# A change to a kernel

A Trainium2 kernel in raw Bass. Each change is traced through the code before it is run; then its result is given, and at the end why.

## The inputs

From the reference program:

~~~python
kernel_name = 'mk_hybrid_d1_jaxref_r4_762c19'
~~~

The reference program's inputs, by name, type and shape:

~~~text
L0_attn_a_x: float32 [8, 512, 256]
L0_attn_a_W_in: float32 [256, 1160]
L0_attn_a_W_out: float32 [512, 256]
L0_attn_a_dt_bias: float32 [8]
L0_attn_a_A_log: float32 [8]
L0_attn_a_D_skip: float32 [8]
L0_attn_a_norm_weight: float32 [512]
L0_attn_b_Wq: float32 [256, 256]
L0_attn_b_Wk: float32 [256, 256]
L0_attn_b_Wv: float32 [256, 256]
L0_attn_b_Wb: float32 [256, 8]
L0_attn_b_ln_w: float32 [256]
L0_attn_b_ln_b: float32 [256]
L0_ffn_w1_w: float32 [1024, 256]
L0_ffn_w1_s: float32 [1024]
L0_ffn_w2_w: float32 [1024, 256]
L0_ffn_w2_s: float32 [1024]
L0_ffn_h1_w: float32 [1024, 1024]
L0_ffn_h1_s: float32 [1024]
L0_ffn_h2_w: float32 [1024, 1024]
L0_ffn_h2_s: float32 [1024]
L0_ffn_w3_w: float32 [256, 1024]
L0_ffn_w3_s: float32 [256]
~~~

## The kernel

This version passes the check below. Parts that the changes do not touch are left out, as marked.

~~~python
from contextlib import ExitStack
import concourse.bass as bass
from concourse import mybir
F32 = mybir.dt.float32
F32R = mybir.dt.float32r
BF16 = mybir.dt.bfloat16
ALU = mybir.AluOpType
ACT = mybir.ActivationFunctionType
AX = mybir.AxisListType
P = 128
B, L, D = 8, 512, 256
NT = L // P
SLOTS = 3
EPS = 1e-5
H, HP, N = 8, 64, 64
DI = H * HP
PAIRS = 16
W_IN = 2 * DI + 2 * N + H
DH, HD = 8, 32
BLK = 32
NB = P // BLK
G = 2
W_QKVB = 3 * D + DH
HID = 1024
KT = HID // P
TOK = 256
UNITS = L // TOK
SLICES = KT + KT // 2 + KT // 2 + 1 + 1
HSLICES = KT + KT // 2 + KT // 2
SSM_STEPS = 8
D1_STEPS, SUB_STEPS, D2_STEPS = 5, BLK - 1, 2 * NB + 1
SUB0 = D1_STEPS * NT
D20 = SUB0 + SUB_STEPS + 2
U_AHEAD, WT_AHEAD = 3, 5
TAIL = 1.0
UNIT = [(1, 1.0)] * KT + [(0.5, 2.0)] * (2 * KT) + [(1, 0.5)] + [(0.5, 2.0)] * 2
D2_END = D20 + D2_STEPS * NT
SSM_END = SSM_STEPS * NT
# ... lines 39 to 52 left out
def shares(d1, inverse, gap, d2):
    return ([v * d1 / (11.8 * NT) for v in (2.8, 4, 2, 2, 1)] * NT + [inverse / 10]
            + [inverse * 0.9 / (SUB_STEPS - 1)] * (SUB_STEPS - 1) + [gap / 2] * 2 + [d2 / (D2_STEPS * NT)] * (D2_STEPS * NT))
def ssm_shares(whole):
    return [v * whole / (24.6 * NT) for v in (1, 5.9, 8.7, 3, 2, 3, 1, 0)] * NT
FIRST_PLAN = spread(ssm_shares(89), UNITS)
PEEL_PLAN = spread(shares(45, 15, 4, 20) + ssm_shares(49.5), 3)
BODY_PLAN = spread(shares(57, 22, 5, 25) + ssm_shares(69), 4)
LATE_PLAN = spread(shares(57, 22, 5, 49.5), 3)
LAST_PLAN = spread(shares(45, 12, 3, 29), 2)
PI = 3.141592653589793
TWO_PI_HI = 6.28125
TWO_PI_LO = 2 * PI - TWO_PI_HI
MAGIC = 1.5 * 2.0 ** 23
PI_SAFE = 3.1415925
FAR = 30000.0
class Signal:
    def __init__(self, handle, per_batch, credit=0):
        self.handle, self.per_batch, self.credit = handle, per_batch, credit
    def at(self, b, n):
        return b * self.per_batch + (n + self.credit)
class Own:
    def __init__(self, eng, sem):
        self.eng, self.sem, self.n = eng, sem, 0
    def restart(self):
        self.eng.sem_clear(self.sem)
        self.n = 0
    def __call__(self, ins):
        self.n += 1
        ins.then_inc(self.sem, 1)
        self.eng.wait_ge(self.sem, self.n)
class Steps:
    def __init__(self, steps):
        self.steps = steps
        self.next = next(steps, None)
    def before(self, position):
        while self.next is not None and self.next < position:
            self.next = next(self.steps, None)
def joined(*stages):
    base = 0
    for stage, first, count in stages:
        for position in stage:
            yield base + position - first
        base += count
def window(attention, ffn, plan):
    att, mlp, done = Steps(attention), Steps(ffn), 0
    for step, slices in enumerate(plan):
        att.before(step + 1)
        done += slices
        mlp.before(done)
    mlp.before(done + 1)
def alone(stage):
    for _ in stage:
        pass
def bcast(ap, axis, n):
    shape = list(ap.unsqueeze(axis).shape)
    shape[axis] = n
    return ap.unsqueeze(axis).broadcast_to(shape)
def hybrid_kernel(nc, x_in, w_in, w_out, dt_bias, a_log, d_skip, norm_w, wqkvb, ln_w, ln_b,
                  w1, w1s, w2, w2s, h1, h1s, h2, h2s, w3, w3s, a_scr, t_scr, out):
    with ExitStack() as ctx:
        def sb(name, shape, dt=F32):
            return ctx.enter_context(nc.sbuf_tensor(name, shape, dt))
        def sem(name):
            return ctx.enter_context(nc.semaphore(name))
# ... lines 118 to 136 left out
        ident = sb("ident", [P, P])
# ... lines 138 to 145 left out
        pool_pad = sb("pool_pad", [P, 1])
# ... lines 147 to 170 left out
        with ExitStack() as ssm:
            def sa(name, shape, dt=F32):
                return ssm.enter_context(nc.sbuf_tensor(name, shape, dt))
# ... lines 174 to 210 left out
        with ExitStack() as dl:
            def sd(name, shape, dt=F32):
                return dl.enter_context(nc.sbuf_tensor(name, shape, dt))
            xnd = sd("xnd", [P, D])
            xTd = sd("xTd", [P, 2, P])
            uw = sd("uw", [P, NT, DH, 2, HD])
            pc = sd("pc", [P, NT, DH, BLK])
            qT = sd("qT", [P, NT, G, P])
            kn = sd("kn", [P, NT, DH, HD])
            ti = sd("ti", [P, BLK, BLK])
            srow = sd("srow", [P, DH])
            rn = sd("rn", [P, DH])
            dbst = sd("dbst", [P, 6])
            dmv = sd("dmv", [P, 2])
            dve_ = sd("dve_", [P, 1])
            drs = sd("drs", [P, 1])
            with ExitStack() as d1:
                def s1_(name, shape):
                    return d1.enter_context(nc.sbuf_tensor(name, shape, F32))
                q_sb = s1_("q_sb", [P, D])
                k_sb = s1_("k_sb", [P, DH, HD])
                sig = s1_("sig", [P, D + DH])
                beta = sig[:, D:]
                ksq = s1_("ksq", [P, DH, HD])
                kT = s1_("kT", [P, G, P])
                kqpad = s1_("kqpad", [P, 2, 4, P])
                bmask = ksq
                amv = q_sb[:].rearrange("p (h i) -> p h i", h=DH)
            with ExitStack() as d2:
                def s2_(name, shape):
                    return d2.enter_context(nc.sbuf_tensor(name, shape, F32))
                au = s2_("au", [P, BLK, BLK])
                prod = s2_("prod", [P, BLK * BLK // 4])
            with ExitStack() as d3:
                def s3_(name, shape):
                    return d3.enter_context(nc.sbuf_tensor(name, shape, F32))
                tbd = s3_("tbd", [P, DH, P])
                pbd = s3_("pbd", [P, DH, P])
                uT = s3_("uT", [P, G, P])
                tif = ti[:].rearrange("p j i -> p (j i)")
                u_sb = [s3_("u_sb", [P, DH, HD])[:], tif[:, 0:D].rearrange("p (h d) -> p h d", h=DH)]
                wT = [s3_("wT", [P, G, P])[:], tif[:, D:2 * D].rearrange("p (g n) -> p g n", g=G)]
                sbd = xTd
                on = xnd
        F = [ctx.enter_context(nc.psum_tensor(f"F{i}", [P, 512], F32)) for i in range(4)]
        Q = [ctx.enter_context(nc.psum_tensor(f"Q{i}", [P, 512], F32)) for i in range(4)]
        w_dma = sem("w_dma")
        wd_dma = sem("wd_dma")
        wr_dma = sem("wr_dma")
        dve_own, act_own, pool_own = sem("dve_own"), sem("act_own"), sem("pool_own")
        pool_gate = sem("pool_gate")
        pe_gate = sem("pe_gate")
        const_done = sem("const_done")
# ... lines 264 to 327 left out
        d_padA = Signal(sem("d_padA"), NT)
        d_padV = Signal(sem("d_padV"), NT)
        d_pad2A = Signal(sem("d_pad2A"), NT)
        d_pad2V = Signal(sem("d_pad2V"), NT)
        d_gram = Signal(sem("d_gram"), 2 * NT)
        d_am = Signal(sem("d_am"), NT)
        d_pc = Signal(sem("d_pc"), NT)
        d_ast = Signal(sem("d_ast"), NT * NB * 16)
        d_aun = Signal(sem("d_aun"), 16)
        d_inv = Signal(sem("d_inv"), 1)
        d_tst = Signal(sem("d_tst"), 16)
        d_tbd = Signal(sem("d_tbd"), NT * NB * 16)
        d_pbd = Signal(sem("d_pbd"), NT)
        d_uwp = Signal(sem("d_uwp"), NT)
        d_uwc = Signal(sem("d_uwc"), NT)
        d_uTp = Signal(sem("d_uTp"), NT)
        d_ur = Signal(sem("d_ur"), NT)
        d_ws = Signal(sem("d_ws"), NT * NB)
        d_u = Signal(sem("d_u"), NT * NB)
        d_sp = Signal(sem("d_sp"), NT * NB)
        d_s = Signal(sem("d_s"), NT * NB)
        d_o = Signal(sem("d_o"), NT)
        d_ost = Signal(sem("d_ost"), NT)
        d_ors = Signal(sem("d_ors"), NT)
        d_done = Signal(sem("d_done"), NT)
        x_v = x_in.rearrange("(b t p) d -> p b t d", p=P, t=NT)
        o_v = out.rearrange("(b t p) d -> p b t d", p=P, t=NT)
        a_store = a_scr.rearrange("t c h i j -> t c i h j")
        a_load = a_scr.rearrange("t c h i j -> (t c h) (i j)")
        t_store = t_scr.rearrange("t c h j i -> (t c h) (j i)")
        t_load = t_scr.rearrange("t c h j i -> t c j h i")
        def uw_step(t):
            return D20 + D2_STEPS * (t - 1) + U_AHEAD if t else D20 - 2
        def wt_step(t):
            return D20 + D2_STEPS * (t - 1) + WT_AHEAD if t else D20 - 1
        def ws_rows(c, g):
            r = BLK * ((c + 1 + g) % 4)
            return slice(r, r + BLK)
        block = ctx.enter_context(nc.Block())
        def ffn_dst(j):
            if j < KT:
                return hA_hi[:, j:j + 1, :], hA_lo[:, j:j + 1, :], 1
            if j < KT + KT // 2:
                k = 2 * (j - KT)
                return hB_hi[:, k:k + 2, :], hB_lo[:, k:k + 2, :], 2
            k = 2 * (j - KT - KT // 2)
            return hA_hi[:, k:k + 2, :], hA_lo[:, k:k + 2, :], 2
        XT_SLICE, W3_SLICE = HSLICES, HSLICES + 1
        def bank_of(s):
            return F[(s + 1) % 4]
        @block.sync
        def _(sp):
# ... lines 380 to 388 left out
            def x_dram(ap, b):
                return ap[:, b] if isinstance(b, int) else ap[:, bass.ds(b, 1)].squeeze(1)
            def x_slot(b):
                return x_sb[:, b % SLOTS] if isinstance(b, int) else x_sb[:, bass.ds(sp.snap(b % SLOTS), 1)].squeeze(1)
            def load(b):
                sp.dma_start(x_slot(b), x_dram(x_v, b)).then_inc(x_loaded.handle, 16)
            def store(b):
                sp.wait_ge(x_final.handle, x_final.at(b, 1))
                sp.dma_start(x_dram(o_v, b), x_slot(b)).then_inc(x_stored.handle, 16)
            def delta(b, late=None):
                for t in range(NT):
                    sp.wait_ge(d_am.handle, d_am.at(b, t + 1))
                    for c in range(NB):
                        sp.dma_start(a_store[t, c], amv[BLK * c:BLK * (c + 1)]).then_inc(d_ast.handle, 16)
                sp.wait_ge(d_ast.handle, d_ast.at(b, NT * NB * 16))
                sp.dma_start(au[:].rearrange("p i j -> p (i j)"), a_load).then_inc(d_aun.handle, 16)
                sp.wait_ge(d_inv.handle, d_inv.at(b, 1))
# ... lines 406 to 408 left out
                for t in range(NT):
                    if t:
                        sp.wait_ge(d_uwp.handle, d_uwp.at(b, t))
                    for c in range(NB):
                        sp.dma_start(tbd[BLK * c:BLK * (c + 1), :, BLK * c:BLK * (c + 1)],
                                     t_load[t, c]).then_inc(d_tbd.handle, 16)
                    if t == 0 and late is not None:
                        late()
            sp.wait_ge(x_loaded.handle, 16)
# ... lines 418 to 422 left out
                def next_batch():
                    store(b - 2)
                    sp.wait_ge(x_loaded.handle, x_loaded.at(b, 16))
                    sp.wait_ge(x_stored.handle, x_stored.at(b - 2, 16))
                    load(b + 1)
# ... lines 428 to 434 left out
        def _(pool):
# ... lines 436 to 438 left out
            def select(out_, in_, pattern, op, fill, mult, base=0):
                own(pool.affine_select(out=out_, in_=in_, pattern=pattern, compare_op=op, fill=fill,
                                       base=base, channel_multiplier=mult))
# ... lines 442 to 463 left out
            def rsqrt(ready, value, dst, var, src, done):
                pool.wait_ge(ready.handle, value)
                pool.sem_inc(pool_gate, 1)
                own(pool.tensor_scalar(var, src, EPS, None, ALU.add))
                pool.tensor_tensor(dst, var, neg_half[:, 0:dst.shape[1]], ALU.pow).then_inc(done.handle, 1)
            def rsqrt_delta(b, u):
                s = slice(2 * u, 2 * u + 2)
                rsqrt(d_stats, d_stats.at(b, u + 1), drstd[:, s], in_ve[:, s], in_mv[:, s, 1], d_rstd)
            def rsqrt_ssm(b):
                rsqrt(a_stats, a_stats.at(b, 1), rstd[:], ve[:], mv[:, :, 1], a_rstd)
            def rsqrt_ffn(p, u, half):
                s = slice(2 * u, 2 * u + 2)
                rsqrt(f_stats, f_stats.at(p, u + 1), frstd2[:, half, s], fve[:, s], fmv2[:, half, s, 1], f_rstd)
            def ffn(p, b, final, units=range(UNITS)):
                for u in units:
                    for j in range(HSLICES):
# ... lines 480 to 486 left out
                        pool.tensor_tensor(lo, hid[:, n % 2, 0:w, :], hi.bitcast(F32),
                                           ALU.subtract).then_inc(f_lo.handle, 1)
                    yield u * SLICES + W3_SLICE + TAIL
                    if not final:
                        rsqrt_delta(b, u)
            def ssm_stage(b, p):
                yield 0
                own(pool.memset(hst[:], 0.0))
                own(pool.memset(phase[:], 0.0))
                pool.sem_inc(a_clear.handle, 1)
                for t in range(NT):
                    yield SSM_STEPS * t + 2
                    pool.wait_ge(a_zx.handle, a_zx.at(b, t + 1))
                    pool.wait_ge(a_sumc.handle, a_sumc.at(b, t + 1))
                    pool.tensor_tensor(xdt[:], xs[:], bcast(dta[:, 0, :], 2, HP), ALU.mult)
                    pool.tensor_tensor(xD[:], xs[:], bcast(d_row[:], 2, HP), ALU.mult)
                    pool.wait_ge(a_dec.handle, a_dec.at(b, t + 1))
                    own(pool.tensor_tensor(wrow[:], decays[:, 2, :], dta[:, 0, :], ALU.mult))
                    pool.tensor_tensor(wx[:], xs[:], bcast(wrow[:], 2, HP), ALU.mult).then_inc(a_wx.handle, 1)
                    yield SSM_STEPS * t + 5
                    pool.wait_ge(a_ysq.handle, a_ysq.at(b, t + 1))
                    pool.sem_inc(pool_gate, 1)
                    own(pool.tensor_scalar(yve[:], yss[:], 1.0 / DI, EPS, ALU.mult, ALU.add))
                    pool.tensor_tensor(yrstd[:], yve[:], neg_half[:, 0:1], ALU.pow).then_inc(a_yr.handle, 1)
                    yield SSM_STEPS * t + 7
                    if t % 2:
                        rsqrt_ffn(p, t // 2, 0)
            def delta_stage(b, p, next_ssm=True):
                yield 0
                own(pool.memset(kqpad[:], 0.0))
                own(pool.memset(ti[:], 0.0))
                own(pool.affine_select(out=ti[:], in_=ti[:], pattern=[[1, BLK], [-1, BLK]],
                                       compare_op=ALU.not_equal, fill=1.0, base=0, channel_multiplier=0))
                pool.sem_inc(d_clear.handle, 1)
                for t in range(NT):
                    yield D1_STEPS * t + 1
                    pool.wait_ge(d_ss.handle, d_ss.at(b, t + 1))
                    pool.tensor_tensor(rn[:], srow[:], neg_half[:], ALU.pow).then_inc(d_rn.handle, 1)
                    pool.wait_ge(d_beta.handle, d_beta.at(b, t + 1))
                    pool.tensor_tensor(bmask[:], bcast(smask[:], 1, DH), bcast(beta, 2, BLK),
                                       ALU.mult).then_inc(d_bm.handle, 1)
                yield SUB0 + SUB_STEPS - 1
                pool.wait_ge(d_inv.handle, d_inv.at(b, 1))
                pool.sem_inc(pool_gate, 1)
                own(pool.memset(tbd[:], 0.0))
                own(pool.memset(sbd[:], 0.0))
                own(pool.memset(pbd[:], 0.0))
                pool.sem_inc(d_clear.handle, 1)
                for t in range(NT):
                    yield D20 + D2_STEPS * t
                    if t:
                        pool.wait_ge(d_o.handle, d_o.at(b, t))
                        pool.sem_inc(pool_gate, 1)
                    own(pool.memset(pool_pad[:], 0.0))
                    for c in range(NB):
                        s = slice(BLK * c, BLK * (c + 1))
                        own(pool.tensor_copy(pbd[s, :, s], pc[s, t]))
                    pool.sem_inc(d_pbd.handle, 1)
                    if t == 2:
                        rsqrt_ffn(p, 0, 1)
                    yield D20 + D2_STEPS * t + D2_STEPS - 1
                    if t == NT - 1 and next_ssm:
                        rsqrt_ssm(b + 2)
                    rsqrt(d_ost, d_ost.at(b, t + 1), drs[:], dve_[:], dmv[:, 1:2], d_ors)
                rsqrt_ffn(p, 1, 1)
            own.restart()
            rsqrt_ssm(0)
            alone(ssm_stage(0, 0))
            rsqrt_ssm(1)
            window(ssm_stage(1, 1), ffn(0, 0, False), FIRST_PLAN)
            def attention(b):
                return joined((delta_stage(b - 1, 2 * b), 0, D2_END), (ssm_stage(b + 1, 2 * b + 1), 0, SSM_END))
            def fresh(b):
                return [(ffn(2 * b - 1, b, False), 0, 2 * SLICES), (ffn(2 * b, b - 1, True, units=(0,)), 0, SLICES)]
            def rest(b):
                return (ffn(2 * b - 2, b - 2, True, units=(1,)), SLICES, SLICES)
# ... lines 563 to 567 left out
            b = B - 1
            window(delta_stage(b - 1, 2 * b, False), joined(rest(b), (ffn(2 * b - 1, b, False), 0, 2 * SLICES)), LATE_PLAN)
            window(delta_stage(b, 2 * b + 1, False), ffn(2 * b, b - 1, True), LAST_PLAN)
            alone(ffn(2 * b + 1, b, True))
        @block.scalar
        def _(act):
# ... lines 574 to 578 left out
            def xt_high(p, s):
                act.wait_ge(f_ps.handle, f_ps.at(p, s + 1))
                act.copy(xf_hi[:].rearrange("p t k n -> p (t k n)"), bank_of(s)[:]).then_inc(f_xhi.handle, 1)
            def ffn(p, b, more=True, units=range(UNITS)):
                for u in units:
                    s0 = u * SLICES
                    for j in range(HSLICES):
# ... lines 586 to 597 left out
                        own(act.activation(hid[:, n % 2, 1, :], ps[:, TOK:2 * TOK], ACT.Gelu,
                                           scale=scales[:, k + 1:k + 2]))
                        act.sem_inc(f_freeA.handle, 1)
                        act.copy(ffn_dst(j)[0], hid[:, n % 2]).then_inc(f_hiA.handle, 1)
                    yield s0 + XT_SLICE + TAIL
                    if u + 1 < UNITS or more:
                        xt_high(p, s0 + XT_SLICE)
            def ssm_stage(b, p):
                for t in range(NT):
                    yield SSM_STEPS * t
                    act.wait_ge(a_xTp.handle, a_xTp.at(b, t + 1))
                    act.copy(xT[:].rearrange("p k n -> p (k n)"), Q[0][:, 0:D]).then_inc(a_xT.handle, 1)
                    yield SSM_STEPS * t + 1
                    nc.scalar.preload_act_table_set("natural_log_exp_and_others")
                    act.wait_ge(a_dtv.handle, a_dtv.at(b, t + 1))
                    own(act.activation(dtab[:], dtv[:], ACT.Abs))
                    own(act.activation(dte[:], dtab[:], ACT.Exp, scale=-1.0))
                    act.activation(dtl[:], dte[:], ACT.Ln, bias=1.0).then_inc(a_soft.handle, 1)
                    act.copy(bc[:].rearrange("p k n -> p (k n)"), Q[3][:, 0:2 * N])
                    act.copy(xs[:].rearrange("p k n -> p (k n)"), Q[2][:])
                    own(act.activation(sz[:], Q[1][:], ACT.Silu))
                    act.sem_inc(a_zx.handle, 1)
                    act.copy(hat[:, :, :, 2 * PAIRS:N], bcast(bc[:, :, 2 * PAIRS:N], 2, H)).then_inc(a_flat.handle, 1)
                    yield SSM_STEPS * t + 2
                    act.wait_ge(a_ang.handle, a_ang.at(b, t + 1))
                    own(act.activation(anga[:], angr[:], ACT.Abs))
                    act.activation(sinT[:], angr[:], ACT.Sin)
                    act.activation(cosT[:], anga[:], ACT.Sin, scale=-1.0, bias=half_pi[:]).then_inc(a_trig.handle, 1)
                    nc.scalar.preload_act_table_set("natural_log_exp_and_others")
                    act.activation(decays[:].rearrange("p k h -> p (k h)"), sums[:, 16:40], ACT.Exp,
                                   scale=-1.0).then_inc(a_dec.handle, 1)
                    act.wait_ge(a_segp.handle, a_segp.at(b, t + 1))
                    act.activation(seg[:, 0:4, :].rearrange("p h t -> p (h t)"), Q[1][:], ACT.Exp, scale=-1.0)
                    act.activation(seg[:, 4:8, :].rearrange("p h t -> p (h t)"), Q[2][:], ACT.Exp,
                                   scale=-1.0).then_inc(a_exp.handle, 1)
                    yield SSM_STEPS * t + 3
                    act.wait_ge(a_hatT.handle, a_hatT.at(b, t + 1))
                    act.copy(bT[:].rearrange("p k n -> p (k n)"), Q[3][:]).then_inc(a_bT.handle, 1)
                    yield SSM_STEPS * t + 5
                    act.wait_ge(a_yv.handle, a_yv.at(b, t + 1))
                    act.activation(yT[:].rearrange("p k n -> p (k n)"), y[:].rearrange("p h d -> p (h d)"),
                                   ACT.Square, accum_out=yss[:]).then_inc(a_ysq.handle, 1)
                    yield SSM_STEPS * t + 6
                    act.wait_ge(a_ysq.handle, a_ysq.at(b, t + 1))
                    act.wait_ge(a_yTp.handle, a_yTp.at(b, t + 1))
                    act.copy(yT[:].rearrange("p k n -> p (k n)"), Q[3][:]).then_inc(a_yT.handle, 1)
            def pads(g, t):
                for h in range(2):
                    s = slice(HD * h, HD * (h + 1))
                    act.copy(kqpad[s, 0, h, :], kT[s, g])
                    last = act.copy(kqpad[s, 1, h, :], qT[s, t, g])
                return last
            def delta_stage(b, p, next_ssm=True):
                for t in range(NT):
                    yield D1_STEPS * t
                    act.wait_ge(d_xTp.handle, d_xTp.at(b, t + 1))
                    act.copy(xTd[:].rearrange("p k n -> p (k n)"), Q[0][:, 0:D]).then_inc(d_xT.handle, 1)
                    yield D1_STEPS * t + 1
                    act.wait_ge(d_proj.handle, d_proj.at(b, t + 1))
                    act.activation(ksq[:].rearrange("p h d -> p (h d)"), Q[1][:, D:2 * D], ACT.Square)
                    act.copy(k_sb[:].rearrange("p h d -> p (h d)"), Q[1][:, D:2 * D])
                    act.activation(sig[:], Q[2][:, 0:D + DH], ACT.Tanh, scale=0.5).then_inc(d_qkv.handle, 1)
                    if t:
                        act.wait_ge(d_ast.handle, d_ast.at(b, t * NB * 16))
                    act.copy(q_sb[:], Q[1][:, 0:D]).then_inc(d_q.handle, 1)
                    yield D1_STEPS * t + 2
                    act.wait_ge(d_kqT.handle, d_kqT.at(b, t + 1))
                    act.copy(qT[:, t].rearrange("p g n -> p (g n)"), Q[3][:, 0:D])
                    own(act.copy(kT[:].rearrange("p g n -> p (g n)"), Q[3][:, D:2 * D]))
                    act.sem_inc(d_kqc.handle, 1)
                    pads(0, t).then_inc(d_padA.handle, 1)
                    yield D1_STEPS * t + 3
                    act.wait_ge(d_gram.handle, d_gram.at(b, 2 * t + 1))
                    pads(1, t).then_inc(d_pad2A.handle, 1)
                for t in range(NT):
                    yield uw_step(t)
                    act.wait_ge(d_uwp.handle, d_uwp.at(b, t + 1))
                    act.copy(wT[t % 2].rearrange("p g n -> p (g n)"), Q[1][:, 0:D])
                    act.copy(uT[:].rearrange("p g n -> p (g n)"), Q[1][:, D:2 * D]).then_inc(d_uwc.handle, 1)
                    yield wt_step(t)
                    act.wait_ge(d_uTp.handle, d_uTp.at(b, t + 1))
                    act.copy(u_sb[t % 2].rearrange("p h d -> p (h d)"), Q[1][:, 0:D]).then_inc(d_ur.handle, 1)
            own.restart()
            alone(ssm_stage(0, 0))
            xt_high(0, -1)
            window(ssm_stage(1, 1), ffn(0, 0), FIRST_PLAN)
            def attention(b):
                return joined((delta_stage(b - 1, 2 * b), 0, D2_END), (ssm_stage(b + 1, 2 * b + 1), 0, SSM_END))
            def fresh(b):
                return [(ffn(2 * b - 1, b), 0, 2 * SLICES), (ffn(2 * b, b - 1, units=(0,)), 0, SLICES)]
            def rest(b):
                return (ffn(2 * b - 2, b - 2, units=(1,)), SLICES, SLICES)
            window(attention(1), joined(*fresh(1)), PEEL_PLAN)
            with act.Fori(2, B - 1) as b:
                own.restart()
                window(attention(b), joined(rest(b), *fresh(b)), BODY_PLAN)
            own.restart()
            b = B - 1
            window(delta_stage(b - 1, 2 * b, False), joined(rest(b), (ffn(2 * b - 1, b), 0, 2 * SLICES)), LATE_PLAN)
            window(delta_stage(b, 2 * b + 1, False), ffn(2 * b, b - 1), LAST_PLAN)
            alone(ffn(2 * b + 1, b, False))
        @block.vector
        def _(dve):
# ... lines 701 to 707 left out
            def x_slot(b):
                if isinstance(b, int):
                    return x_sb[:, b % SLOTS]
                return x_sb[:, bass.ds(dve.snap(b % SLOTS), 1)].squeeze(1)
            def ssm_stats(b):
                dve.wait_ge(x_loaded.handle, x_loaded.at(b, 16))
                x = x_slot(b)
                for t in range(NT):
                    last = dve.bn_stats(bst[:, t, :], x[:, t, :])
                own(last)
                for t in range(NT):
                    last = dve.bn_aggr(mv[:, t, :], bst[:, t, :])
                last.then_inc(a_stats.handle, 1)
            def unit_stats(x, t, means, done):
                for i in range(2):
                    last = dve.bn_stats(fbst[:, i, :], x[:, t + i, :])
                own(last)
                for i in range(2):
                    last = dve.bn_aggr(means[:, t + i, :], fbst[:, i, :])
                last.then_inc(done.handle, 1)
            def normed(dst, x, t, mean, dev):
                return dve.tensor_scalar(dst, x[:, t, :], mean[:, t, 0:1], dev[:, t:t + 1],
                                         ALU.subtract, ALU.mult)
            def first_ssm(b):
                dve.wait_ge(a_rstd.handle, a_rstd.at(b, 1))
                normed(xn[:], x_slot(b), 0, mv, rstd).then_inc(a_xn.handle, 1)
            def first_delta(b):
                dve.wait_ge(d_rstd.handle, d_rstd.at(b, UNITS))
                normed(xnd[:], x_slot(b), 0, in_mv, drstd).then_inc(d_xn.handle, 1)
            def norm_unit(p, x, u, half):
                dve.wait_ge(f_rstd.handle, f_rstd.at(p, u + 1))
                normed(xnf[:, 0, :], x, 2 * u, fmv2[:, half], frstd2[:, half])
                normed(xnf[:, 1, :], x, 2 * u + 1, fmv2[:, half], frstd2[:, half]).then_inc(f_xn.handle, 1)
            def xt_low(p, s, p_to, u):
                dve.wait_ge(f_xhi.handle, f_xhi.at(p_to, u + 1))
                dve.tensor_tensor(xf_lo[:].rearrange("p t k n -> p (t k n)"), bank_of(s)[:],
                                  xf_hi[:].rearrange("p t k n -> p (t k n)").bitcast(F32),
                                  ALU.subtract).then_inc(f_xlo.handle, 1)
                dve.wait_ge(f_xlo.handle, f_xlo.at(p_to, u + 1))
                dve.sem_inc(f_freeV.handle, 1)
# ... lines 748 to 788 left out
            def ssm_stage(b, p, next_delta=None):
                yield 0
                x = x_slot(b)
                for t in range(NT):
# ... lines 793 to 826 left out
                    dve.tensor_tensor(rot[:, :, :, 0], r1, r2, ALU.add)
                    dve.tensor_tensor(rot[:, :, :, 1], r3, r4, ALU.subtract).then_inc(a_hat.handle, 1)
                    yield SSM_STEPS * t + 3
                    dve.wait_ge(a_hatT.handle, a_hatT.at(b, t + 1))
# ... lines 831 to 859 left out
                    own(dve.scalar_tensor_tensor(x[:, t, :], Q[2][:, 0:D], yrstd[:], x[:, t, :],
                                                 ALU.mult, ALU.add))
                    dve.sem_inc(a_res.handle, 1)
                    if t % 2:
                        unit_stats(x, t - 1, fmv2[:, 0], f_stats)
                if next_delta is not None:
                    first_delta(next_delta)
            def pads(g, t):
                for h in range(2, 4):
                    s = slice(HD * h, HD * (h + 1))
                    dve.tensor_copy(kqpad[s, 0, h, :], kT[s, g])
                    last = dve.tensor_copy(kqpad[s, 1, h, :], qT[s, t, g])
                return last
            def delta_stage(b, p, next_ssm=True):
                yield 0
                x = x_slot(b)
                for t in range(NT):
# ... lines 877 to 883 left out
                    own(dve.tensor_scalar(sig[:], sig[:], 0.5, 0.5, ALU.mult, ALU.add))
                    dve.sem_inc(d_beta.handle, 1)
                    own(dve.tensor_tensor(sig[:, 0:D], Q[2][:, 0:D], sig[:, 0:D], ALU.mult))
                    dve.tensor_tensor(uw[:, t, :, 0, :], sig[:, 0:D].rearrange("p (h d) -> p h d", h=DH),
                                      bcast(beta, 2, HD), ALU.mult)
                    dve.wait_ge(d_rn.handle, d_rn.at(b, t + 1))
                    own(dve.tensor_tensor(kn[:, t], k_sb[:], bcast(rn[:], 2, HD), ALU.mult))
                    dve.sem_inc(d_kn.handle, 1)
                    dve.tensor_tensor(uw[:, t, :, 1, :], kn[:, t], bcast(beta, 2, HD), ALU.mult)
                    if t + 1 < NT:
                        normed(xnd[:], x, t + 1, in_mv, drstd).then_inc(d_xn.handle, 1)
# ... lines 895 to 904 left out
                    dve.tensor_tensor(amv.rearrange("p (g h) i -> p g h i", g=G), gram[:, 0],
                                      bmask[:].rearrange("p (g h) i -> p g h i", g=G),
                                      ALU.mult).then_inc(d_am.handle, 1)
                    own(dve.tensor_tensor(pc[:, t].rearrange("p (g h) i -> p g h i", g=G), gram[:, 1],
                                          umask[:].unsqueeze(1).unsqueeze(1).broadcast_to([P, G, 4, BLK]), ALU.mult))
                    dve.sem_inc(d_pc.handle, 1)
                for j in range(BLK - 1):
                    yield SUB0 + j
                    if j == 0:
                        dve.wait_ge(d_aun.handle, d_aun.at(b, 16))
                    below = BLK - 1 - j
                    pr = prod[:, 0:(j + 1) * below].rearrange("p (c i) -> p c i", c=j + 1)
                    rest = ti[:, 0:j + 1, j + 1:BLK]
                    own(dve.tensor_tensor(pr, bcast(ti[:, 0:j + 1, j], 2, below),
                                          bcast(au[:, j + 1:BLK, j], 1, j + 1), ALU.mult))
                    own(dve.tensor_tensor(rest, rest, pr, ALU.subtract))
                dve.sem_inc(d_inv.handle, 1)
                def normed_o(t):
                    dve.wait_ge(d_ors.handle, d_ors.at(b, t + 1))
                    own(dve.tensor_scalar(on[:], Q[2][:, 0:D], dmv[:, 0:1], drs[:], ALU.subtract, ALU.mult))
                    dve.sem_inc(d_done.handle, 1)
                    own(dve.tensor_tensor(on[:], on[:], lnw_row[:], ALU.mult))
                    own(dve.tensor_tensor(on[:], on[:], lnb_row[:], ALU.add))
                    own(dve.tensor_tensor(x[:, t, :], x[:, t, :], on[:], ALU.add))
                    if t % 2:
                        unit_stats(x, t - 1, fmv2[:, 1], f_stats)
                for t in range(NT):
                    for c in range(NB):
                        n = t * NB + c
                        s = slice(BLK * c, BLK * (c + 1))
                        yield D20 + D2_STEPS * t + 2 * c
                        if c == 0:
                            if t == 0:
                                dve.wait_ge(d_clear.handle, d_clear.at(b, 2))
                            dve.wait_ge(d_ur.handle, d_ur.at(b, t + 1))
                        dve.wait_ge(d_ws.handle, d_ws.at(b, n + 1))
                        for g in range(G):
                            us = u_sb[t % 2][s, 4 * g:4 * g + 4].rearrange("p h d -> p (h d)")
                            last = dve.scalar_tensor_tensor(us, Q[0][ws_rows(c, g), g * P:(g + 1) * P], -1.0, us,
                                                            ALU.mult, ALU.add)
                        last.then_inc(d_u.handle, 1)
                        if c == 0 and t:
                            normed_o(t - 1)
                        yield D20 + D2_STEPS * t + 2 * c + 1
                        dve.wait_ge(d_sp.handle, d_sp.at(b, n + 1))
                        dve.tensor_tensor(sbd[:].rearrange("p g (h d) -> p g h d", h=4),
                                          bcast(Q[3][:, 0:G * HD].rearrange("p (g d) -> p g d", g=G), 2, 4),
                                          bcast(bcast(bdmask[:], 2, HD), 1, G), ALU.mult).then_inc(d_s.handle, 1)
                    yield D20 + D2_STEPS * t + D2_STEPS - 1
                    if t == NT - 1 and next_ssm:
                        ssm_stats(b + 2)
                    dve.wait_ge(d_o.handle, d_o.at(b, t + 1))
                    own(dve.bn_stats(dbst[:], Q[2][:, 0:D]))
                    dve.bn_aggr(dmv[:], dbst[:]).then_inc(d_ost.handle, 1)
                normed_o(NT - 1)
                if next_ssm:
                    first_ssm(b + 2)
            own.restart()
            ssm_stats(0)
            first_ssm(0)
            alone(ssm_stage(0, 0))
            ssm_stats(1)
            first_ssm(1)
            norm_unit(0, x_slot(0), 0, 0)
            xt_low(0, -1, 0, 0)
            window(ssm_stage(1, 1), ffn(0, 0, False, 1), FIRST_PLAN)
            first_delta(0)
            def attention(b):
                return joined((delta_stage(b - 1, 2 * b), 0, D2_END), (ssm_stage(b + 1, 2 * b + 1, b), 0, SSM_END))
            def fresh(b):
                return [(ffn(2 * b - 1, b, False, b - 1, 1), 0, 2 * SLICES),
                        (ffn(2 * b, b - 1, True, units=(0,)), 0, SLICES)]
            def rest(b):
                return (ffn(2 * b - 2, b - 2, True, b, 0, units=(1,)), SLICES, SLICES)
# ... lines 979 to 983 left out
            b = B - 1
            window(delta_stage(b - 1, 2 * b, False),
                   joined(rest(b), (ffn(2 * b - 1, b, False, b - 1, 1), 0, 2 * SLICES)), LATE_PLAN)
            first_delta(b)
            window(delta_stage(b, 2 * b + 1, False), ffn(2 * b, b - 1, True, b, 1), LAST_PLAN)
            alone(ffn(2 * b + 1, b, True))
        @block.tensor
        def _(pe):
# ... lines 992 to 1008 left out
            def xt(p, s, p_to, u):
                pe.wait_ge(f_xn.handle, f_xn.at(p_to, u + 1))
                ps = bank(p, s)
                for t in range(2):
                    for k in range(2):
                        o = (2 * t + k) * P
                        last = pe.transpose(ps[:, o:o + P], xnf[:, t, k * P:(k + 1) * P], ident[:])
                last.then_inc(f_ps.handle, 1)
            def ffn(p, b, more=True, units=range(UNITS)):
# ... lines 1018 to 1069 left out
            def ssm_stage(b, p):
                for t in range(NT):
# ... lines 1072 to 1124 left out
                    for h in range(H):
                        e, hp = h % 2, h // 2
                        r = slice(64 * e, 64 * e + 64)
                        pe.matmul(Q[2 * e][:, hp * HP:(hp + 1) * HP], cT[r, hp, :], hst[r, hp, :],
                                  start=True, stop=True)
# ... lines 1130 to 1136 left out
                    for k in range(4):
                        last = pe.transpose(Q[3][:, k * P:(k + 1) * P],
                                            y[:, 2 * k:2 * k + 2, :].rearrange("p h d -> p (h d)"), ident[:])
                    last.then_inc(a_yTp.handle, 1)
                    yield SSM_STEPS * t + 7
# ... lines 1142 to 1145 left out
            def delta_stage(b, p, next_ssm=True):
                for t in range(NT):
                    yield D1_STEPS * t
                    pe.wait_ge(d_xn.handle, d_xn.at(b, t + 1))
                    for k in range(2):
                        last = pe.transpose(Q[0][:, k * P:(k + 1) * P], xnd[:, k * P:(k + 1) * P], ident[:])
                    last.then_inc(d_xTp.handle, 1)
                    yield D1_STEPS * t + 1
# ... lines 1154 to 1165 left out
                    for i, src in enumerate((q_sb[:], knf)):
                        for g in range(G):
                            o = (2 * i + g) * P
                            last = pe.transpose(Q[3][:, o:o + P], src[:, g * P:(g + 1) * P], ident[:])
                    last.then_inc(d_kqT.handle, 1)
                    for g in range(G):
                        yield D1_STEPS * t + 3 + g
                        padA, padV = ((d_padA, d_padV), (d_pad2A, d_pad2V))[g]
                        pe.wait_ge(padA.handle, padA.at(b, t + 1))
                        pe.wait_ge(padV.handle, padV.at(b, t + 1))
                        for c in range(NB):
                            s = slice(BLK * c, BLK * (c + 1))
                            last = pe.matmul(Q[1][s, g * 256:(g + 1) * 256].rearrange("p (k i) -> p k i", k=8),
                                             kT[:, g, s], kqpad[:, :, :, s].rearrange("p k h i -> p (k h) i"),
                                             start=True, stop=True)
                        last.then_inc(d_gram.handle, 1)
                def form_uw(t):
                    pe.wait_ge(d_tbd.handle, d_tbd.at(b, (t + 1) * NB * 16))
                    if t:
                        pe.wait_ge(d_ur.handle, d_ur.at(b, t))
                    for i in range(2):
                        for h in range(DH):
                            r = slice(HD * (h % 4), HD * (h % 4 + 1))
                            o = (2 * i + h // 4) * P
                            last = pe.matmul(Q[1][r, o:o + P], uw[:, t, h, 1 - i, :], tbd[:, h, :],
                                             start=True, stop=True)
                    last.then_inc(d_uwp.handle, 1)
                def transpose_u(t):
                    pe.wait_ge(d_uwc.handle, d_uwc.at(b, t + 1))
                    for g in range(G):
                        last = pe.transpose(Q[1][:, g * P:(g + 1) * P], uT[:, g, :], ident[:])
                    last.then_inc(d_uTp.handle, 1)
                def query(t, c):
                    s = slice(BLK * c, BLK * (c + 1))
                    for g in range(G):
                        pe.matmul(Q[2][s, g * P:(g + 1) * P], qT[:, t, g, s], sbd[:, g, :],
                                  start=(g == 0), stop=False, skip_group_check=True)
                yield uw_step(0)
                form_uw(0)
                yield wt_step(0)
                transpose_u(0)
                for t in range(NT):
                    for c in range(NB):
                        n = t * NB + c
                        s = slice(BLK * c, BLK * (c + 1))
                        step = D20 + D2_STEPS * t + 2 * c
                        yield step
                        if c == 0:
                            pe.wait_ge(d_ur.handle, d_ur.at(b, t + 1))
                        if n:
                            pe.wait_ge(d_s.handle, d_s.at(b, n))
                        for g in range(G):
                            last = pe.matmul(Q[0][ws_rows(c, g), g * P:(g + 1) * P], wT[t % 2][:, g, s], sbd[:, g, :],
                                             start=True, stop=True)
                        last.then_inc(d_ws.handle, 1)
                        if c:
                            query(t, c)
                        yield step + 1
                        if c == 0:
                            if t:
                                pe.wait_ge(d_done.handle, d_done.at(b, t))
                            query(t, c)
                        pe.wait_ge(d_u.handle, d_u.at(b, n + 1))
                        pe.sem_inc(pe_gate, 1)
                        for h in range(DH):
                            r = slice(HD * (h % 4), HD * (h % 4 + 1))
                            g = h // 4
                            last = pe.matmul(Q[3][r, g * HD:(g + 1) * HD], kn[s, t, h, :], u_sb[t % 2][s, h, :],
                                             start=(n == 0 and g == 0), stop=(n == NT * NB - 1),
                                             skip_group_check=True)
                        last.then_inc(d_sp.handle, 1)
                        if t + 1 < NT:
                            if step + 1 == uw_step(t + 1):
                                form_uw(t + 1)
                            if step + 1 == wt_step(t + 1):
                                transpose_u(t + 1)
                    yield D20 + D2_STEPS * t + D2_STEPS - 1
                    pe.wait_ge(d_pbd.handle, d_pbd.at(b, t + 1))
                    for h in range(DH):
                        last = pe.matmul(Q[2][:, h * HD:(h + 1) * HD], pbd[:, h, :], u_sb[t % 2][:, h, :],
                                         start=False, stop=True, skip_group_check=True)
                    last.then_inc(d_o.handle, 1)
            alone(ssm_stage(0, 0))
            xt(0, -1, 0, 0)
            pe.wait_ge(wr_dma, 16 * 5)
            pe.wait_ge(wd_dma, 16)
            window(ssm_stage(1, 1), ffn(0, 0), FIRST_PLAN)
            def attention(b):
                return joined((delta_stage(b - 1, 2 * b), 0, D2_END), (ssm_stage(b + 1, 2 * b + 1), 0, SSM_END))
            def fresh(b):
                return [(ffn(2 * b - 1, b), 0, 2 * SLICES), (ffn(2 * b, b - 1, units=(0,)), 0, SLICES)]
            def rest(b):
                return (ffn(2 * b - 2, b - 2, units=(1,)), SLICES, SLICES)
# ... lines 1259 to 1261 left out
            b = B - 1
            window(delta_stage(b - 1, 2 * b, False), joined(rest(b), (ffn(2 * b - 1, b), 0, 2 * SLICES)), LATE_PLAN)
            window(delta_stage(b, 2 * b + 1, False), ffn(2 * b, b - 1), LAST_PLAN)
            alone(ffn(2 * b + 1, b, False))
def kernel(**inputs):
    import numpy as np
# ... lines 1268 to 1270 left out
    def flat(v):
        return np.ascontiguousarray(v)
    def column(v, k):
        return flat(v.reshape(k, P).T)
# ... lines 1275 to 1295 left out
    }
    nc = bacc.Bacc("TRN2", target_bir_lowering=False, num_devices=1)
    args = [nc.dram_tensor(f"{k}_dram", v.shape, F32, kind="ExternalInput").ap() for k, v in arrays.items()]
    a_scr = nc.dram_tensor("a_scr", (NT, NB, DH, BLK, BLK), F32, kind="Internal").ap()
    t_scr = nc.dram_tensor("t_scr", (NT, NB, DH, BLK, BLK), F32, kind="Internal").ap()
    out = nc.dram_tensor("out_dram", (B * L, D), F32, kind="ExternalOutput").ap()
# ... lines 1302 to 1305 left out
~~~

## The check

Each version is built for the chip and then run in the instruction-level simulator with its race detector on. The run must end, and the outputs must be finite and agree with the reference within bounds. A version can fail by a data race, a semaphore race, a deadlock, NaN or inf, wrong values, a read of memory that it has not written, or a refusal by the build. The simulator fills memory that was never written with NaN and refuses most reads of bytes that still belong to an earlier tile.

## Change 1, to the kernel above

~~~diff
--- before.py
+++ after.py
@@ -245,7 +245,7 @@
                 def s3_(name, shape):
                     return d3.enter_context(nc.sbuf_tensor(name, shape, F32))
                 tbd = s3_("tbd", [P, DH, P])
-                pbd = s3_("pbd", [P, DH, P])
+                oT = s3_("oT", [P, G, P])
                 uT = s3_("uT", [P, G, P])
                 tif = ti[:].rearrange("p j i -> p (j i)")
                 u_sb = [s3_("u_sb", [P, DH, HD])[:], tif[:, 0:D].rearrange("p (h d) -> p h d", h=DH)]
@@ -337,7 +337,8 @@
         d_inv = Signal(sem("d_inv"), 1)
         d_tst = Signal(sem("d_tst"), 16)
         d_tbd = Signal(sem("d_tbd"), NT * NB * 16)
-        d_pbd = Signal(sem("d_pbd"), NT)
+        d_oTp = Signal(sem("d_oTp"), NT)
+        d_oT = Signal(sem("d_oT"), NT)
         d_uwp = Signal(sem("d_uwp"), NT)
         d_uwc = Signal(sem("d_uwc"), NT)
         d_uTp = Signal(sem("d_uTp"), NT)
@@ -360,6 +361,8 @@
             return D20 + D2_STEPS * (t - 1) + U_AHEAD if t else D20 - 2
         def wt_step(t):
             return D20 + D2_STEPS * (t - 1) + WT_AHEAD if t else D20 - 1
+        def ot_step(t):
+            return D20 + D2_STEPS * t + 2 * NB - 1
         def ws_rows(c, g):
             r = BLK * ((c + 1 + g) % 4)
             return slice(r, r + BLK)
@@ -530,18 +533,9 @@
                 pool.sem_inc(pool_gate, 1)
                 own(pool.memset(tbd[:], 0.0))
                 own(pool.memset(sbd[:], 0.0))
-                own(pool.memset(pbd[:], 0.0))
                 pool.sem_inc(d_clear.handle, 1)
                 for t in range(NT):
                     yield D20 + D2_STEPS * t
-                    if t:
-                        pool.wait_ge(d_o.handle, d_o.at(b, t))
-                        pool.sem_inc(pool_gate, 1)
-                    own(pool.memset(pool_pad[:], 0.0))
-                    for c in range(NB):
-                        s = slice(BLK * c, BLK * (c + 1))
-                        own(pool.tensor_copy(pbd[s, :, s], pc[s, t]))
-                    pool.sem_inc(d_pbd.handle, 1)
                     if t == 2:
                         rsqrt_ffn(p, 0, 1)
                     yield D20 + D2_STEPS * t + D2_STEPS - 1
@@ -669,6 +663,9 @@
                     yield D1_STEPS * t + 3
                     act.wait_ge(d_gram.handle, d_gram.at(b, 2 * t + 1))
                     pads(1, t).then_inc(d_pad2A.handle, 1)
+                def copy_o(t):
+                    act.wait_ge(d_oTp.handle, d_oTp.at(b, t + 1))
+                    act.copy(oT[:].rearrange("p g n -> p (g n)"), Q[2][:, 0:D]).then_inc(d_oT.handle, 1)
                 for t in range(NT):
                     yield uw_step(t)
                     act.wait_ge(d_uwp.handle, d_uwp.at(b, t + 1))
@@ -677,6 +674,11 @@
                     yield wt_step(t)
                     act.wait_ge(d_uTp.handle, d_uTp.at(b, t + 1))
                     act.copy(u_sb[t % 2].rearrange("p h d -> p (h d)"), Q[1][:, 0:D]).then_inc(d_ur.handle, 1)
+                    if t:
+                        yield ot_step(t - 1)
+                        copy_o(t - 1)
+                yield ot_step(NT - 1)
+                copy_o(NT - 1)
             own.restart()
             alone(ssm_stage(0, 0))
             xt_high(0, -1)
@@ -921,7 +923,7 @@
                 dve.sem_inc(d_inv.handle, 1)
                 def normed_o(t):
                     dve.wait_ge(d_ors.handle, d_ors.at(b, t + 1))
-                    own(dve.tensor_scalar(on[:], Q[2][:, 0:D], dmv[:, 0:1], drs[:], ALU.subtract, ALU.mult))
+                    own(dve.tensor_scalar(on[:], Q[2][:, D:2 * D], dmv[:, 0:1], drs[:], ALU.subtract, ALU.mult))
                     dve.sem_inc(d_done.handle, 1)
                     own(dve.tensor_tensor(on[:], on[:], lnw_row[:], ALU.mult))
                     own(dve.tensor_tensor(on[:], on[:], lnb_row[:], ALU.add))
@@ -954,7 +956,7 @@
                     if t == NT - 1 and next_ssm:
                         ssm_stats(b + 2)
                     dve.wait_ge(d_o.handle, d_o.at(b, t + 1))
-                    own(dve.bn_stats(dbst[:], Q[2][:, 0:D]))
+                    own(dve.bn_stats(dbst[:], Q[2][:, D:2 * D]))
                     dve.bn_aggr(dmv[:], dbst[:]).then_inc(d_ost.handle, 1)
                 normed_o(NT - 1)
                 if next_ssm:
@@ -1198,8 +1200,9 @@
                 def query(t, c):
                     s = slice(BLK * c, BLK * (c + 1))
                     for g in range(G):
-                        pe.matmul(Q[2][s, g * P:(g + 1) * P], qT[:, t, g, s], sbd[:, g, :],
-                                  start=(g == 0), stop=False, skip_group_check=True)
+                        o = g * P + BLK * c
+                        pe.matmul(Q[2][:, o:o + BLK], sbd[:, g, :], qT[:, t, g, s],
+                                  start=(c == 0 and g == 0), stop=False, skip_group_check=True)
                 yield uw_step(0)
                 form_uw(0)
                 yield wt_step(0)
@@ -1223,7 +1226,7 @@
                         yield step + 1
                         if c == 0:
                             if t:
-                                pe.wait_ge(d_done.handle, d_done.at(b, t))
+                                pe.wait_ge(d_oT.handle, d_oT.at(b, t))
                             query(t, c)
                         pe.wait_ge(d_u.handle, d_u.at(b, n + 1))
                         pe.sem_inc(pe_gate, 1)
@@ -1234,16 +1237,24 @@
                                              start=(n == 0 and g == 0), stop=(n == NT * NB - 1),
                                              skip_group_check=True)
                         last.then_inc(d_sp.handle, 1)
+                        for h in range(DH):
+                            r = slice(HD * (h % 4), HD * (h % 4 + 1))
+                            o = h // 4 * P + BLK * c
+                            last = pe.matmul(Q[2][r, o:o + BLK], u_sb[t % 2][s, h, :], pc[s, t, h, :],
+                                             start=False, stop=True, skip_group_check=True)
+                        if c == NB - 1:
+                            last.then_inc(d_oTp.handle, 1)
                         if t + 1 < NT:
                             if step + 1 == uw_step(t + 1):
                                 form_uw(t + 1)
                             if step + 1 == wt_step(t + 1):
                                 transpose_u(t + 1)
                     yield D20 + D2_STEPS * t + D2_STEPS - 1
-                    pe.wait_ge(d_pbd.handle, d_pbd.at(b, t + 1))
-                    for h in range(DH):
-                        last = pe.matmul(Q[2][:, h * HD:(h + 1) * HD], pbd[:, h, :], u_sb[t % 2][:, h, :],
-                                         start=False, stop=True, skip_group_check=True)
+                    pe.wait_ge(d_oT.handle, d_oT.at(b, t + 1))
+                    if t:
+                        pe.wait_ge(d_done.handle, d_done.at(b, t))
+                    for g in range(G):
+                        last = pe.transpose(Q[2][:, D + g * P:D + (g + 1) * P], oT[:, g, :], ident[:])
                     last.then_inc(d_o.handle, 1)
             alone(ssm_stage(0, 0))
             xt(0, -1, 0, 0)
~~~

### Trace

1. Hunks in order.
- `pbd` [P, 8, 128] becomes `oT` [P, 2, 128], which moves `uT`, `u_sb[0]` and `wT[0]` down.
- `d_pbd` goes; `d_oTp` and `d_oT` arrive, NT per batch.
- `ot_step(t)` = D20 + 9t + 7.
- Pool loses the `pbd` memset, the `d_o` wait with its gate, the `pool_pad` memset and the four copies.
- ACT gains `copy_o`: Q[2][:, 0:256] to `oT`.
- DVE `bn_stats` and `normed_o` read Q[2][:, 256:512].
- `query` swaps operands and writes all partitions, columns g*128+32c.
- The PE wait before `query(t, 0)` changes from `d_done` to `d_oT`.
- Eight matmuls per block add u and `pc` into Q[2]; the last block signals `d_oTp`.
- The tail waits for `d_oT` and `d_done`, then transposes `oT` into Q[2][:, 256:512].

2. SBUF aliasing. Does the moved d3 layout tread on live d1 or d2 bytes? In floats per partition, d2 has `au` at 0 to 1024 and `prod` at 1024 to 1280. New d3 has `tbd` 0 to 1024, `oT` 1024 to 1280, `uT` to 1536, `u_sb[0]` to 1792, `wT[0]` to 2048. In d1, `kqpad` is at 1288 to 2312. ACT writes `uT` and `wT` after `d_uwp`, which PE raises after its gram matmuls, so `kqpad` is finished. `oT` is written after `d_oTp`, which follows PE's `d_u` wait, which follows DVE's `d_inv`, so `prod` is finished. Before the next stage, Pool passes `d_ost` of the last t, which follows `d_o` and so PE's last read of `oT`. The layout closes.

3. Values. Is the transposed product right? `query` uses `sbd[:, g, :]` as the stationary operand (K=128, 128 columns) and `qT[:, t, g, s]` as the moving one (32 columns), giving (head, dv) by token. The new product uses `u_sb[t % 2][s, h, :]` as [32 j, 32 d] and `pc[s, t, h, :]` as [32 j, 32 i], landing at rows 32(h%4), columns (h//4)*128+32c. The old `pbd[s, :, s]` held the same `pc` as the stationary operand, so this is the transpose of the old sum. Transposing `oT` restores token by channel. The shapes agree.

4. Who orders `pc` before PE? DVE writes it under `own`, raises `d_pc`, and later raises `d_u`. PE waits for `d_u.at(b, n + 1)` before the new reads. That wait closes it without Pool.

5. Written bits. For c=0, g=0 `start=True` clears Q[2] on all quadrants and writes columns 0 to 32. g=1 overwrites 128 to 160. The c=0 u matmuls find bits set and add. At c=1 columns 32 to 64 and 160 to 192 are still clear and are overwritten, then added to. At c=3 the same holds for 96 to 128 and 224 to 256. The tail transposes may clear the bank's bits, but they follow every addition for that t, and the next `query` starts afresh. The PSUM page of the Trainium skill says a clear leaves data alone, so the later `start=True` does not spoil columns 256 to 512.

6. Deadlock. ACT positions for t=1 are D20+3, +5, +7, increasing. PE raises `d_oTp` at D20+7 and waits for `d_oT` at D20+8. The last pair is D20+34 and D20+35. The tail's `d_done.at(b, t)` asks for `normed_o(t-1)`, which DVE runs at c=0 of t. Pool still answers `d_ost` with `d_ors`. No cycle appears.

7. Is `oT` overwritten too early? `copy_o(t)` follows `d_oTp(t)`, which PE raises after its transposes for t-1 in program order; that page states matmuls complete in order. Closed.

8. Does `d_oT` cover what `d_done` covered? Take t=0 going to t=1 with b=0. PE waits for `d_oT` 1 and writes Q[2][:, 256:512], raising `d_o` to 1. DVE then runs `own(dve.bn_stats(dbst[:], Q[2][:, D:2 * D]))`, raises `d_ost`, and later reads the same columns in `normed_o(0)`, which raises `d_done` only after that read.

9. PE meanwhile enters t=1, c=0, n=4. It waits for `d_ur` 2, which ACT raised after the transpose issued at D20+5. It waits for `d_s` 4, which DVE raised before waiting for `d_o`. It writes Q[0], raises `d_ws`, then meets `pe.wait_ge(d_oT.handle, d_oT.at(b, t))`, value 1, already passed before the transposes. It therefore issues `query(1, 0)` into Q[2] columns 0 to 32 and 128 to 160, all partitions. No wait here names any DVE action after `d_o` 1. `bn_stats` and this write are unordered.

10. The addresses are disjoint: is the bank too? Each Q tensor is [P, 512] F32, 2 KiB per partition, exactly one bank, so columns 0 to 255 and 256 to 511 share it. The PSUM page says a TensorE write and a VectorE read in the same bank and quadrant collide even at different columns; both accesses here span all four quadrants. The bank conflict stands.

11. Does a later wait hide it? `d_u` 5 puts the c=0 u matmuls after `bn_stats`, since `bn_stats` is under `own`. But DVE raises `d_u` before calling `normed_o(0)`, so those matmuls also write Q[2] while the `normed_o` read is pending or running. Neither pair has an edge. `query(1, 1)` is safe: it needs `d_s` 5, which DVE raises after `normed_o(0)`. The conflict thus lies in c=0 of t=1, 2 and 3.

12. ACT against DVE: `copy_o(1)` follows `d_oTp` 2, which needs `d_u` 6 and later values, raised after `normed_o(0)` had read. That pair is ordered. At the end of a stage, `normed_o(3)` precedes DVE's next `first_ssm` or `first_delta`, whose signal PE needs. The waits at the next Q[2] projection are left out and not guessed at.

13. Operands: PE writes PSUM, ACT and DVE read PSUM with one PSUM input each, and the u matmuls start at partitions 0, 32, 64 and 96 on both sides. Nothing here is refused by a stated rule.

14. Ranking: arithmetic, layout and progress all hold. The first fault met is PE's `query(1, 0)` against DVE's `bn_stats` in bank Q[2], followed by the c=0 u matmuls against `normed_o(0)`. The removed `d_done` wait was the only edge there. The missing order exists on every schedule, so the forecast is a race report for a PSUM bank conflict; the remaining doubt is whether the detector compares by bank or by byte.

Verdict before the run: it fails with a data race (chance of passing: 21 in 100).

### Result

The version failed with a data race.

~~~text
PsumBankConflict: PSUM bank conflict (core 0): DVE READ(Q2) and the earlier PE WRITE(Q2) both use PSUM bank 6, partitions 0-31, and nothing orders them: the earlier instruction is PE instruction #2022 and engine DVE is only synchronized with PE instructions through #2006.
Prior Instruction I-10655 :  PE Matmult out=[dt.float32@Q2_set+128:[[512, 128], [1, 32]]] in=[dt.float32@qT_set+384:[[1024, 128], [1, 32]], dt.float32@xTd_set+128:[[256, 128], [1, 128]]] start_tensor_calc=False stop_tensor_calc=False tile_size=(128, 128) tile_position=(0, 0) 
Current Instruction I-5317 : DVE BNStats wait:S[d_o]>=1 out=[dt.float32@dbst_set:[[6, 128], [1, 6]]] in=[dt.float32@Q2_set+256:[[512, 128], [1, 256]]]  update:S[dve_own]++1
~~~

## Trying a fix

Steps 8 to 11: bank 6 is `Q2`; the DVE reader is `bn_stats` after `d_o` 1, the PE writer, #2022 at column 128, is `query(1, 0)` with g=1. PE needs `d_done`, not `d_oT`, before each `query(t, 0)`; this also holds back the u matmuls.

~~~diff
--- before.py
+++ after.py
@@ -1227,5 +1227,5 @@
                         if c == 0:
                             if t:
-                                pe.wait_ge(d_oT.handle, d_oT.at(b, t))
+                                pe.wait_ge(d_done.handle, d_done.at(b, t))
                             query(t, c)
                         pe.wait_ge(d_u.handle, d_u.at(b, n + 1))
~~~

`d_done` t follows both DVE reads of `Q2` for t-1, and PE has already waited for `d_oT` t in its tail. No cycle appears: DVE needs only `d_ws` and `d_ur` before `normed_o(t-1)`, both raised earlier, and Pool answers `d_ost`. The tail's own `d_done` wait becomes redundant but harmless. The remaining risk is a hidden fault in the later batches or in left-out waits on the next `Q2` projection; it looks small. Chance of passing: 88 in 100.

The patched version passed the check.

The run confirms that the one-line wait closes the reported pair and that no other fault shows; it does not show by itself that the c=0 u matmuls needed the wait, and the patched version was not run on a chip. The patch cures the fault. It gives up overlap of `query(t, 0)` and those matmuls with the reads of t-1, as the original kernel did, and keeps the rest of the change.

## Why change 1 failed

The deciding rule, from the PSUM page of the Trainium skill and repeated by the message, is that bank and quadrant count, not bytes. In the kernel before the change, `pe.wait_ge(d_done.handle, d_done.at(b, t))` stood before `query(t, 0)` and kept both DVE reads ahead of it. Change 1 put a wait on `d_oT` there, which follows only ACT's copy and neither DVE read.

On a chip an overlap in time would raise `PSUM_COLLISION` and give wrong read data, by the PSUM page; no chip run shows it (not run).

The trace in hindsight. Steps 8 to 10 decided it, and they hold: they name the exact pair and the shared bank. The result settles the doubt left in step 14: the checker compares by bank and partitions, since the reported columns do not overlap. Step 11's second pair, the c=0 u matmuls against the `normed_o` read, was not reported; the code supports it, because `d_u` is raised before `normed_o(t - 1)`. The patched version orders that pair too, as PE passes the `d_done` wait before those matmuls. Step 12 left the waits at the next Q[2] projection open because those lines are left out.

To carry over. When a wait on a reader's completion is replaced because the read moved to other columns, check whether the new columns lie in the same PSUM bank and quadrants as the next TensorE write; if so, the old reader still needs an edge to that write.
